# A change to a kernel

A Trainium2 kernel in Tile for eight cores. Each change is traced through the code before it is run; then its result is given, and at the end why.

## The reference

~~~python
import numpy as np
import jax
import jax.numpy as jnp
def _softmax(x, axis=-1):
    return jax.nn.softmax(x, axis=axis)
def _gelu(x):
    return jax.nn.gelu(x, approximate=True)
def _silu(x):
    return jax.nn.silu(x)
def _sigmoid(x):
    return jax.nn.sigmoid(x)
def _layernorm(x, axis=-1, eps=1e-05):
    m = jnp.mean(x, axis=axis, keepdims=True)
    v = jnp.var(x, axis=axis, keepdims=True)
    return (x - m) / jnp.sqrt(v + eps)
def _scatter_add(tgt, idx, src, axis=0):
    return tgt.at[idx].add(src)
def _segment_sum(src, seg, n):
    return jax.ops.segment_sum(src, seg, n)
kernel_name = 'mk_xattn_seq_d1_seqx_r4_30b351'
def setup_float32(seed: int=0):
    np.random.seed(seed)
    _w = jnp.asarray
    def _rec_inputs():
        import jax
        import jax.numpy as jnp
        _rk = jax.random.key(0)
        x = -0.0001233 + 1 * jax.random.normal(jax.random.fold_in(_rk, 1), (128, 128, 320), jnp.float32)
        _lenS = 128 - jax.random.randint(jax.random.fold_in(_rk, 7), (128,), 0, max(1, 128 // 4) + 1, jnp.int32)
        _lenS2 = 128 - jax.random.randint(jax.random.fold_in(_rk, 8), (128,), 0, max(1, 128 // 4) + 1, jnp.int32)
        _ctx_2048P = jax.random.normal(jax.random.fold_in(_rk, 11), (128, 16, 512), jnp.float32)
        _ctx_2048c = jax.random.dirichlet(jax.random.fold_in(_rk, 511), 0.3 * jnp.ones((16,), jnp.float32), (128, 128))
        _ctx_2048t = jnp.einsum('bsk,bkd->bsd', _ctx_2048c, _ctx_2048P)
        _ctx_2048t = _ctx_2048t * jax.lax.rsqrt(jnp.mean(jnp.square(_ctx_2048t)) + 1e-12) * 0.953939
        ctx_2048 = 0.00266749 + 0.998873 * (_ctx_2048t + 0.3 * jax.random.normal(jax.random.fold_in(_rk, 611), (128, 128, 512), jnp.float32))
        return (x, ctx_2048)
    x, ctx_2048 = _rec_inputs()
    def _L0_xattn_setup():
        import jax, jax.numpy as jnp
        import numpy as np
        B, S, C = (2, 1024, 320)
        CA = 512
        HEADS = 20
        HD = C // HEADS
        N_TXT, N_OBJ, N_OTH, N_IP = (77, 4, 4, 16)
        SCALE_OBJ = SCALE_OTH = SCALE_IP = 1.0
        RESCALE = 1.0
        def _heads(x):
            b, l, _ = x.shape
            return x.reshape(b, l, HEADS, HD).transpose(0, 2, 1, 3)
        def _merge(x):
            b, h, l, d = x.shape
            return x.transpose(0, 2, 1, 3).reshape(b, l, h * d)
        def _sdpa(q, k, v):
            scale = 1.0 / np.sqrt(HD).astype(np.float32)
            s = jnp.einsum('bhqd,bhkd->bhqk', q, k) * scale
            p = jax.nn.softmax(s, axis=-1)
            return jnp.einsum('bhqk,bhkd->bhqd', p, v)
        key = jax.random.key(0)
        ks = jax.random.split(key, 16)
        g = lambda k, shp, fan: jax.random.normal(k, shp, jnp.float32) / np.sqrt(fan).astype(np.float32)
        return {'hidden_states': jax.random.normal(ks[0], (B, S, C), jnp.float32), 'encoder_hidden_states': jax.random.normal(ks[1], (B, N_TXT + N_OBJ + N_OTH + N_IP, CA), jnp.float32), 'to_q_w': g(ks[2], (C, C), C), 'to_k_w': g(ks[3], (CA, C), CA), 'to_v_w': g(ks[4], (CA, C), CA), 'to_k_object_w': g(ks[5], (CA, C), CA), 'to_v_object_w': g(ks[6], (CA, C), CA), 'to_k_others_w': g(ks[7], (CA, C), CA), 'to_v_others_w': g(ks[8], (CA, C), CA), 'to_k_ip_w': g(ks[9], (CA, C), CA), 'to_v_ip_w': g(ks[10], (CA, C), CA), 'to_out_w': g(ks[11], (C, C), C), 'to_out_b': jnp.zeros((C,), jnp.float32)}
    _L0_xattn_all = _L0_xattn_setup()
    _L0_xattn_in = {k: v for k, v in _L0_xattn_all.items() if k in ('to_q_w', 'to_k_w', 'to_v_w', 'to_k_object_w', 'to_v_object_w', 'to_k_others_w', 'to_v_others_w', 'to_k_ip_w', 'to_v_ip_w', 'to_out_w', 'to_out_b')}
    del _L0_xattn_all
    return {'x': x, 'ctx_2048': ctx_2048, 'L0_xattn_to_q_w': _L0_xattn_in['to_q_w'], 'L0_xattn_to_k_w': _L0_xattn_in['to_k_w'], 'L0_xattn_to_v_w': _L0_xattn_in['to_v_w'], 'L0_xattn_to_k_object_w': _L0_xattn_in['to_k_object_w'], 'L0_xattn_to_v_object_w': _L0_xattn_in['to_v_object_w'], 'L0_xattn_to_k_others_w': _L0_xattn_in['to_k_others_w'], 'L0_xattn_to_v_others_w': _L0_xattn_in['to_v_others_w'], 'L0_xattn_to_k_ip_w': _L0_xattn_in['to_k_ip_w'], 'L0_xattn_to_v_ip_w': _L0_xattn_in['to_v_ip_w'], 'L0_xattn_to_out_w': _L0_xattn_in['to_out_w'], 'L0_xattn_to_out_b': _L0_xattn_in['to_out_b']}
def reference_float32(x, ctx_2048, L0_xattn_to_q_w, L0_xattn_to_k_w, L0_xattn_to_v_w, L0_xattn_to_k_object_w, L0_xattn_to_v_object_w, L0_xattn_to_k_others_w, L0_xattn_to_v_others_w, L0_xattn_to_k_ip_w, L0_xattn_to_v_ip_w, L0_xattn_to_out_w, L0_xattn_to_out_b):
    import jax
    import jax.numpy as jnp
    def _L0_xattn_ref(hidden_states, encoder_hidden_states, to_q_w, to_k_w, to_v_w, to_k_object_w, to_v_object_w, to_k_others_w, to_v_others_w, to_k_ip_w, to_v_ip_w, to_out_w, to_out_b):
        import jax, jax.numpy as jnp
        import numpy as np
        B, S, C = (2, 1024, 320)
        CA = 512
        HEADS = 20
        HD = C // HEADS
        N_TXT, N_OBJ, N_OTH, N_IP = (77, 4, 4, 16)
        SCALE_OBJ = SCALE_OTH = SCALE_IP = 1.0
        RESCALE = 1.0
        def _heads(x):
            b, l, _ = x.shape
            return x.reshape(b, l, HEADS, HD).transpose(0, 2, 1, 3)
        def _merge(x):
            b, h, l, d = x.shape
            return x.transpose(0, 2, 1, 3).reshape(b, l, h * d)
        def _sdpa(q, k, v):
            scale = 1.0 / np.sqrt(HD).astype(np.float32)
            s = jnp.einsum('bhqd,bhkd->bhqk', q, k) * scale
            p = jax.nn.softmax(s, axis=-1)
            return jnp.einsum('bhqk,bhkd->bhqd', p, v)
        residual = hidden_states
        end = N_TXT
        ehs_txt = encoder_hidden_states[:, :end]
        ehs_obj = encoder_hidden_states[:, end:end + N_OBJ]
        ehs_oth = encoder_hidden_states[:, end + N_OBJ:end + N_OBJ + N_OTH]
        ehs_ip = encoder_hidden_states[:, end + N_OBJ + N_OTH:]
        q = _heads(hidden_states @ to_q_w)
        h_txt = _sdpa(q, _heads(ehs_txt @ to_k_w), _heads(ehs_txt @ to_v_w))
        h_obj = _sdpa(q, _heads(ehs_obj @ to_k_object_w), _heads(ehs_obj @ to_v_object_w))
        h_oth = _sdpa(q, _heads(ehs_oth @ to_k_others_w), _heads(ehs_oth @ to_v_others_w))
        h_ip = _sdpa(q, _heads(ehs_ip @ to_k_ip_w), _heads(ehs_ip @ to_v_ip_w))
        out = _merge(h_txt) + SCALE_OBJ * _merge(h_obj) + SCALE_OTH * _merge(h_oth) + SCALE_IP * _merge(h_ip)
        out = out @ to_out_w + to_out_b
        out = (out + residual) / RESCALE
        return out
    x = _L0_xattn_ref(x, ctx_2048, L0_xattn_to_q_w, L0_xattn_to_k_w, L0_xattn_to_v_w, L0_xattn_to_k_object_w, L0_xattn_to_v_object_w, L0_xattn_to_k_others_w, L0_xattn_to_v_others_w, L0_xattn_to_k_ip_w, L0_xattn_to_v_ip_w, L0_xattn_to_out_w, L0_xattn_to_out_b)
    return x
_drawn_inputs = setup_float32
def setup_float32(seed=0):
    import zlib
    import numpy as np
    out = dict(_drawn_inputs(seed))
    spreads = {'L0_xattn_to_out_b': (0.0, 0.1)}
    factors = {}
    for name, (base, spread) in spreads.items():
        noise = np.random.default_rng([zlib.crc32(name.encode()), seed]).standard_normal(out[name].shape)
        drawn = base * np.exp(spread * noise) if base else spread * noise
        out[name] = jnp.asarray(drawn.astype(out[name].dtype))
    for name, factor in factors.items():
        out[name] = (out[name] * factor).astype(out[name].dtype)
    return out
def setup_inputs():
    return {k: jnp.asarray(v).astype(jnp.bfloat16) for k, v in setup_float32(0).items()}
def reference(**inputs):
    out = reference_float32(**{k: v.astype(jnp.float32) for k, v in inputs.items()})
    return jax.tree.map(lambda v: v.astype(jnp.bfloat16), out)
~~~

## The kernel

This version passes the check below.

~~~python
import contextlib
import itertools
from concourse import mybir, bass
from concourse.libnrt import get_dma_mask_from_physical, logical_to_physical_core_id, PhysicalAddress
from concourse.masks import make_identity
P = 128
BF = mybir.dt.bfloat16
F32 = mybir.dt.float32
AF = mybir.ActivationFunctionType
ALU = mybir.AluOpType
AX = mybir.AxisListType
NB, S, C, CA, H, D = 16, 128, 320, 512, 20, 16
SEGS = [(0, 0, 77, 0), (3, 85, 128, 77)]
NK = 120
PFX = "L0_xattn_to_"
WK = ["k_w", "k_object_w", "k_others_w", "k_ip_w"]
WV = ["v_w", "v_object_w", "v_others_w", "v_ip_w"]
NCHUNK = 8
PER = NB // NCHUNK
NLAND = 4
SEND, STORE = 17, 20
BIG = 2.0 ** 90
PE_SUM, PE_RES = 6, 7
TR, OP, LATE = 13, 15, 8
PTB = (3, 3, 3)
MANUAL = {mybir.EngineType.SP, mybir.EngineType.Pool}
def input_shard_spec():
    return {}
def kernel(tc, ins, outs):
    nc = tc.nc
    x, ctx = ins["x"], ins["ctx_2048"]
    out = outs[0]
    ov = out.rearrange("b q c -> q b c")
    w = {k[len(PFX):]: v for k, v in ins.items() if k.startswith(PFX)}
    NG = NB // 4
    keep = contextlib.ExitStack()
    const = keep.enter_context(tc.sbuf_pool(name="const", bufs=1))
    ps = keep.enter_context(tc.psum_pool(name="ps", bufs=2))
    with (
        keep,
        contextlib.ExitStack() as fast,
    ):
        big = fast.enter_context(tc.sbuf_pool(name="big", bufs=1))
        work = fast.enter_context(tc.sbuf_pool(name="work", bufs=2))
        wq = const.tile([P, 6, C], BF, name="wq")
        wkv = [const.tile([P, 4, 2 * C], BF, name=f"wkv{s}") for s in range(4)]
        wo = const.tile([P, 3, C], BF, name="wo")
        bias = const.tile([P, C], BF, name="bias")
        xTs = [big.tile([P, 5, 256], BF, name=f"xT{g}") for g in range(NG)]
        cTs = [big.tile([P, 4, 512], BF, name=f"cT{g}") for g in range(NG)]
        vaug = [big.tile([P, 4, 4, H, D + 1], BF, name=f"vaug{i}") for i in range(2)]
        st = [big.tile([P, 4, H, D + 1], BF, name=f"st{i}") for i in range(2)]
        wide = lambda j: PER * C + 2 * (j % NLAND == NLAND - 1)
        mine = [big.tile([P, wide(j)], BF, name=f"mine{j}") for j in range(NCHUNK)]
        land = [big.tile([P, 7, wide(j)], BF, name=f"land{j}") for j in range(NLAND)]
        ident = const.tile([P, P], BF, name="ident")
        mk = const.tile([P, 4], F32, name="mk")
        me = const.tile([P, 1], F32, name="me")
        mo = const.tile([P, 1], F32, name="mo")
        rsum = const.tile([P, 4 * H], F32, name="rsum")
        esum = const.tile([P, NB, 3], F32, name="esum")
        ones = const.tile([P, 1], BF, name="ones")
        spsum = ps.tile([P, 2, 512], F32, name="s", tag="s")
        pid = nc.sync.partition_id()
        def load_xT(g):
            src = x[bass.ds(pid * NB + 4 * g, 4)].rearrange("b (i t) c -> (b i) (t c)", t=2)
            nc.sync.dma_start_transpose(out=xTs[g][:], in_=src)
        def load_cT(g):
            nc.sync.dma_start_transpose(out=cTs[g][:], in_=ctx[bass.ds(pid * NB + 4 * g, 4)].rearrange("b s c -> (b s) c"))
        def load_xn(g):
            xn = work.tile([P, 4, C], BF, name="xn")
            nc.sync.dma_start(out=xn[:], in_=x[bass.ds(pid * NB + 4 * g, 4)].rearrange("b q c -> q b c"))
            return xn
        def load_k(eng, s):
            eng.dma_start(out=wkv[s][:, :, 0:C], in_=w[WK[s]].rearrange("(k p) c -> p k c", p=P))
        def load_v(eng, s):
            eng.dma_start(out=wkv[s][:, :, C:2 * C], in_=w[WV[s]].rearrange("(k p) c -> p k c", p=P))
        qw, ow = w["q_w"], w["out_w"]
        nc.scalar.dma_start(out=wq[:, 0:2, :], in_=qw[0:256].rearrange("(k p) c -> p k c", p=P))
        nc.scalar.dma_start(out=wq[0:64, 2, :], in_=qw[256:320])
        nc.scalar.dma_start(out=wq[64:128, 3, :], in_=qw[0:64])
        nc.scalar.dma_start(out=wq[:, 4:6, :], in_=qw[64:320].rearrange("(k p) c -> p k c", p=P))
        load_k(nc.scalar, 0)
        load_xT(0)
        cs = const.tile([NB, 8, CA], BF, name="cs")
        nc.sync.dma_start(out=cs[:], in_=ctx[bass.ds(pid * NB, NB), 77:85, :])
        load_cT(0)
        for i in (3, 1, 2):
            load_k(nc.sync, i)
        for i in (0, 3, 1, 2):
            load_v(nc.sync, i)
        load_xT(1)
        load_cT(1)
        nc.sync.dma_start(out=wo[:, 0:2, :], in_=ow[0:256].rearrange("(k p) c -> p k c", p=P))
        nc.sync.dma_start(out=wo[0:64, 2, :], in_=ow[256:320])
        nc.sync.dma_start(out=wo[64:128, 2, :], in_=ow[256:320])
        nc.sync.dma_start(out=bias[:], in_=w["out_b"][:].unsqueeze(0).to_broadcast([P, C]))
        junk = const.tile([P, 512], BF, name="junk")
        nc.gpsimd.memset(junk[:], 0.0)
        nc.vector.memset(wq[64:128, 2, :], 0.0)
        nc.vector.memset(wq[0:64, 3, :], 0.0)
        nc.gpsimd.memset(mk[:], 1.0)
        nc.gpsimd.memset(rsum[:], 0.0)
        nc.gpsimd.memset(ones[:], 1.0)
        nc.gpsimd.memset(land[-1][:, :, PER * C:], 0.0)
        nc.gpsimd.memset(mine[-1][:, PER * C:], 0.0)
        nc.gpsimd.affine_select(out=mk[:], in_=mk[:], pattern=[[-32, 4]], compare_op=ALU.is_ge, fill=0.0, base=0, channel_multiplier=1)
        nc.gpsimd.affine_select(out=mk[:], in_=mk[:], pattern=[[32, 4]], compare_op=ALU.is_ge, fill=0.0, base=15, channel_multiplier=-1)
        nc.vector.tensor_reduce(out=me[:], in_=mk[:], axis=AX.X, op=ALU.add)
        nc.vector.tensor_scalar(mo[:], me[:], -1.0, 1.0, ALU.mult, ALU.add)
        make_identity(nc, ident[:])
        nc.vector.memset(vaug[0][:], 0.0)
        nc.vector.memset(st[0][:, :, :, D:D + 1], 1.0)
        nc.vector.memset(st[1][:, :, :, D:D + 1], 1.0)
        nc.gpsimd.memset(vaug[1][:], 0.0)
        def misc(shape, dt=F32):
            return ps.tile(shape, dt, name="m", tag="m")
        def proj(g, zs):
            xT, cT = xTs[g], cTs[g]
            if g not in res:
                q = work.tile([P, 5, 256], BF, name="q")
                ke = work.tile([P, 5, 256], BF, name="ke")
                ko = work.tile([P, 5, 256], BF, name="ko")
                kr = work.tile([P, 3, 512], BF, name="kr")
                res[g] = (q, ke, ko, vaug[g % 2], kr)
            q, ke, ko, va, kr = res[g]
            s1 = st[g % 2]
            nz = len(zs)
            nb, z0 = 2 * nz, zs[0]
            bsl = slice(z0, 4, 3 - nz)
            zsl = slice(z0, z0 + nz)
            csl = slice(128 * z0, 128 * (z0 + nz))
            def keys(t, row, a=0, b=NK):
                if isinstance(row, int):
                    return t[:, row, 0:256].rearrange("p (z s) -> p z s", z=2)[:, zsl, a:b]
                return t[:, row, 0:256].rearrange("p n (z s) -> p n z s", z=2)[:, :, zsl, a:b]
            ks = {0: [(0, 0), (1, 1), (2, 2)], 1: [(3, 2), (4, 3), (5, 4)]}
            cv = cT[:].rearrange("p k (b s) -> p k b s", b=4)
            xv = xT[:].rearrange("p k (b i) -> p k b i", b=4)
            def kvproj(col):
                pk = misc([P, nb, 128])
                for s, a, b, o in SEGS:
                    for k in range(4):
                        nc.tensor.matmul(pk[:, :, o:o + b - a], lhsT=wkv[s][:, k, col:col + 128], rhs=cv[:, k, bsl, a:b],
                                         start=k == 0, stop=k == 3)
                return pk
            def kvhalf(pk, i, col):
                for s, a, b, o in SEGS:
                    for k in range(4):
                        for n in range(2):
                            nc.tensor.matmul(pk[64 * n:64 * n + 64, i, :, o:o + b - a], lhsT=wkv[s][:, k, col:col + 64],
                                             rhs=cv[:, k, 2 * n + z0:2 * n + z0 + nz, a:b], start=k == 0, stop=k == 3)
            for m in range(2):
                pq = misc([P, 2, nb, 64])
                for par in range(2):
                    for n, (kw, kx) in enumerate(ks[par]):
                        nc.tensor.matmul(pq[:, par], lhsT=wq[:, kw, m * 128:m * 128 + 128], rhs=xv[:, kx, bsl, :], start=n == 0, stop=n == 2)
                qv = q[:, 2 * m:2 * m + 2, csl].rearrange("p n (b i t) -> p t (n b) i", b=nz, t=2) if nz == 2 else \
                    q[:, 2 * m:2 * m + 2, csl].rearrange("p n (i t) -> p t n i", t=2)
                nc.scalar.copy(qv, pq[:])
                yield
            pq = misc([P, 2, nz, 64])
            for par in range(2):
                for n, (kw, kx) in enumerate(ks[par]):
                    for h in range(2):
                        nc.tensor.matmul(pq[64 * h:64 * h + 64, par], lhsT=wq[:, kw, 256:320],
                                         rhs=xv[:, kx, 2 * h + z0:2 * h + z0 + nz, :], start=n == 0, stop=n == 2)
            nc.scalar.copy(q[:, 4, csl].rearrange("p (b i t) -> p t b i", b=nz, t=2), pq[:])
            yield
            for m in range(2):
                pk = kvproj(128 * m)
                pv_ = pk[:, :, 0:NK].rearrange("p (n b) s -> p n b s", n=2)
                nc.scalar.activation(keys(ke, slice(2 * m, 2 * m + 2)), pv_, AF.Copy, scale=me[:])
                nc.vector.tensor_scalar(keys(ko, slice(2 * m, 2 * m + 2)), pv_, mo[:], None, ALU.mult)
                for dst, src in ((ke, kes), (ko, kos)):
                    nc.gpsimd.tensor_copy(keys(dst, slice(2 * m, 2 * m + 2), NK, P), src[:, m, g, :, zsl, :])
                yield
            pk = misc([P, 2, nz, 128])
            kvhalf(pk, 0, 256)
            kvhalf(pk, 1, C)
            nc.scalar.activation(keys(ke, 4), pk[:, 0, :, 0:NK], AF.Copy, scale=me[:])
            nc.vector.tensor_scalar(keys(ko, 4), pk[:, 0, :, 0:NK], mo[:], None, ALU.mult)
            for dst, src in ((ke, kes), (ko, kos)):
                for n in range(2):
                    rr = slice(64 * n, 64 * n + 64)
                    nc.gpsimd.tensor_copy(keys(dst, 4, NK, P)[rr], src[rr, 2, g, n, zsl, :])
            nc.scalar.copy(keys(kr, 0), pk[:, 1, :, 0:NK])
            yield
            for m in range(2):
                pk = kvproj(384 + 128 * m)
                nc.scalar.copy(kr[:, 1 + m, :].rearrange("p (n z s) -> p n z s", n=2, z=2)[:, :, zsl, 0:NK],
                               pk[:, :, 0:NK].rearrange("p (n b) s -> p n b s", n=2))
                yield
            for z in zs:
                tv = misc([P, 5, 128], BF)
                nc.tensor.transpose(tv[0:NK, 0], kr[:, 0, z * 128:z * 128 + NK], ident[:])
                for n in range(2):
                    c0 = (2 * n + z) * 128
                    for m in range(2):
                        nc.tensor.transpose(tv[0:NK, 1 + 2 * n + m], kr[:, 1 + m, c0:c0 + NK], ident[:])
                nc.vector.tensor_copy(s1[0:NK, z:4:2, 0:4, 0:D], tv[0:NK, 0].rearrange("p (b h d) -> p b h d", b=2, d=D))
                nc.vector.tensor_copy(s1[0:NK, z:4:2, 4:H, 0:D], tv[0:NK, 1:5].rearrange("p (b m) (h d) -> p b (m h) d", b=2, d=D))
                if z == zs[-1]:
                    if zs[0] == 0:
                        for s in (1, 2):
                            nc.sync.dma_start(out=vaug[g % 2][NK + 4 * (s - 1):NK + 4 * s, :, s],
                                              in_=vdram[:, :, :].rearrange("(s t b) h d -> s t b h d", s=2, t=4)[s - 1, :, 4 * g:4 * g + 4])
                    for s, a, b, o in SEGS:
                        nc.sync.dma_start(out=va[o:o + b - a, bsl, s], in_=s1[o:o + b - a, bsl])
                yield
        kes = const.tile([P, 3, NG, 2, 2, 8], BF, name="kes")
        kos = const.tile([P, 3, NG, 2, 2, 8], BF, name="kos")
        vsp = const.tile([P, H, D + 1], BF, name="vsp")
        vdram = nc.dram_tensor("vdram", [P, H, D + 1], BF)
        def specials():
            csT = const.tile([P, 4, P], BF, name="csT")
            tc_ = misc([P, 4, 8, NB], BF)
            for k in range(4):
                for t in range(8):
                    nc.tensor.transpose(tc_[:, k, t], cs[:, t, 128 * k:128 * k + 128], ident[0:NB, 0:NB])
            nc.vector.tensor_copy(csT[:], tc_[:].rearrange("p k t b -> p k (t b)"))
            yield
            pk = misc([P, 3, 8, NB])
            for m in range(3):
                for i in range(2):
                    for k in range(4):
                        for n in ((0,) if m < 2 else (0, 1)):
                            rr = slice(0, 128) if m < 2 else slice(64 * n, 64 * n + 64)
                            nc.tensor.matmul(pk[rr, m, 4 * i:4 * i + 4], lhsT=wkv[1 + i][:, k, 128 * m:min(128 * m + 128, C)],
                                             rhs=csT[:, k, 64 * i:64 * i + 64], start=k == 0, stop=k == 3)
            for dst, msk in ((kes, me), (kos, mo)):
                nc.vector.tensor_scalar(dst[:].rearrange("p m g n z s -> p m (g n z) s"), pk[:].rearrange("p m s b -> p m b s"), msk[:], None, ALU.mult)
            yield
            pw = misc([P, C])
            for k in range(4):
                for i in range(2):
                    nc.tensor.matmul(pw[64 * i:64 * i + 64], lhsT=csT[:, k, 64 * i:64 * i + 64], rhs=wkv[1 + i][:, k, C:2 * C],
                                     start=k == 0, stop=k == 3)
            nc.vector.memset(vsp[:, :, D:D + 1], 1.0)
            nc.vector.tensor_copy(vsp[:, :, 0:D], pw[:].rearrange("p (h d) -> p h d", d=D))
            nc.sync.dma_start(out=vdram[:, :, :], in_=vsp[:])
            yield
        res, pts, xbs, ots, ons, tps = {}, {}, {}, {}, {}, {}
        def s_unit(t, u):
            g, p, n = t // 4, t // 2, t % 2
            z = p % 2
            b = z + 2 * n
            q, ke, ko, va, _ = res[g]
            if u == 1:
                return
            us = (2,) if u == 2 else (0, 1)
            w_ = 256 if u == 2 else 512
            sps = {v: ps.tile([P, 2, 512], F32, name="s", tag="s") for v in us}
            c0 = z * 128
            for m in ((2,) if u == 2 else (0, 1)):
                for e, kk in enumerate((ke, ko)):
                    for v in us:
                        for i in range(2):
                            r = 2 * (n if u == 2 else v) + i
                            rr = slice(32 * r, 32 * r + 32)
                            row = 4 if u == 2 else 2 * m + n
                            cc0 = (2 * (m % 2) + e) * 128
                            nc.tensor.matmul(sps[v][:, i, cc0:cc0 + 128], lhsT=kk[rr, row, c0:c0 + 128],
                                             rhs=q[rr, row, c0:c0 + 128], start=True, stop=True, tile_position=(32 * r, 0))
            for v in us:
                pt = work.tile([P, 2, w_], BF, name=f"pt{v}", bufs=PTB[v])
                nc.scalar.activation(pt[:], sps[v][:, :, 0:w_], AF.Exp, scale=0.25, accum_out=esum[:, t, v:v + 1])
                pts[t, v] = pt
        def pv(t, gi):
            g, p, n = t // 4, t // 2, t % 2
            b = p % 2 + 2 * n
            va = res[g][3]
            if gi == 0:
                ons[p, n] = (work.tile([P, 4, C], BF, name="on", bufs=4), work.tile([P, 4 * H], F32, name="rl", bufs=4))
            on, rl = ons[p, n]
            h0, nh = ((0, 7), (7, 7), (14, 6))[gi]
            o = ps.tile([P, 7, 4, D + 1], F32, name="o", tag="o")
            for j in range(nh):
                h = h0 + j
                m, r, e = h // 8, (h % 8) // 2, h % 2
                pt = pts[t, 2 if m == 2 else r // 2]
                cc0 = (2 * (m % 2) + e) * 128
                nc.tensor.matmul(o[:, j], lhsT=pt[:, r % 2, cc0:cc0 + 128], rhs=va[:, b, :, h, :], start=True, stop=True)
            rv = rl[:, 4 * h0:4 * (h0 + nh)].rearrange("p (h s) -> p h s", s=4)
            nc.vector.reciprocal(rv, o[:, 0:nh, :, D])
            nc.vector.tensor_tensor(on[:].rearrange("p s (h d) -> p h s d", d=D)[:, h0:h0 + nh],
                                    o[:, 0:nh, :, 0:D], rv.unsqueeze(3).to_broadcast([P, nh, 4, D]), ALU.mult)
            if gi == 2 and t < NB - 1:
                nc.gpsimd.tensor_tensor(rsum[:], rsum[:], rl[:], ALU.add)
            elif gi == 2:
                tot = work.tile([P, 3], F32, name="tot", bufs=1)
                for i, part in enumerate((esum[:].rearrange("p b u -> p (b u)"), rsum[:], rl[:])):
                    nc.vector.tensor_reduce(out=tot[:, i:i + 1], in_=part, axis=AX.X, op=ALU.add)
                nc.vector.tensor_tensor(tot[:, 0:1], tot[:, 0:1], tot[:, 1:2], ALU.add)
                nc.vector.tensor_tensor(mine[-1][:, PER * C:PER * C + 1], tot[:, 0:1], tot[:, 2:3], ALU.add)
            if gi == 2 and p < PE_SUM:
                t2 = work.tile([P, 2, C], BF, name="t2")
                nc.gpsimd.tensor_tensor(t2[:], on[:, 0:2], on[:, 2:4], ALU.add)
                os_ = work.tile([P, 1, C], BF, name="os", bufs=4)
                nc.gpsimd.tensor_tensor(os_[:, 0], t2[:, 0], t2[:, 1], ALU.add)
                ons[p, n] = (os_, rl)
        def trans(p):
            ot = work.tile([P, 5, 128], BF, name="ot")
            tp = ps.tile([P, 5, 128], BF, name="s", tag="s")
            for n in range(2):
                src = ons[p, n][0]
                for m in range(2):
                    nc.tensor.transpose(tp[:, 2 * n + m], src[:, 0, m * 128:m * 128 + 128], ident[:])
                nc.tensor.transpose(tp[64 * n:64 * n + 64, 4], src[:, 0, 256:320], ident[:])
            nc.vector.tensor_copy(ot[:], tp[:])
            ots[p] = ot
        def trans_sum(p, n):
            if n == 0:
                ots[p] = work.tile([P, 5, 128], BF, name="ot")
            ot, src = ots[p], ons[p, n][0]
            tp = ps.tile([P, 4, 128], F32, name="s", tag="s")
            for m in range(3):
                w_ = 128 if m < 2 else 64
                dst = tp[:, m] if m < 2 else tp[64 * n:64 * n + 64, 2]
                for k in range(4):
                    nc.tensor.matmul(dst, lhsT=src[:, k, m * 128:m * 128 + w_], rhs=ident[:], start=k == 0, stop=k == 3)
            nc.scalar.copy(ot[:, 2 * n:2 * n + 2], tp[:, 0:2])
            nc.scalar.copy(ot[64 * n:64 * n + 64, 4], tp[64 * n:64 * n + 64, 2])
        def oproj(p, ns=(0, 1)):
            g, z = divmod(p, 2)
            ot = ots[p]
            for n in ns:
                po = misc([P, C])
                rr = slice(64 * n, 64 * n + 64)
                if p >= PE_RES:
                    nc.tensor.matmul(po[:], lhsT=ident[:], rhs=xbs[g][0][:, z + 2 * n], start=True, stop=False)
                    nc.tensor.matmul(po[:], lhsT=ident[:], rhs=bias[:], start=False, stop=False)
                nc.tensor.matmul(po[:], lhsT=ot[:, 2 * n], rhs=wo[:, 0], start=p < PE_RES, stop=False)
                nc.tensor.matmul(po[:], lhsT=ot[:, 2 * n + 1], rhs=wo[:, 1], start=False, stop=False)
                nc.tensor.matmul(po[:], lhsT=ot[rr, 4], rhs=wo[rr, 2], start=False, stop=True)
                dst = mine[p][:, n * C:n * C + C]
                if p < PE_RES:
                    nc.vector.tensor_tensor(dst, po[:], xbs[g][1][:, z + 2 * n], ALU.add)
                else:
                    nc.scalar.copy(dst, po[:])
        def residual_load(g):
            xbs[g] = (load_xn(g), work.tile([P, 4, C], F32, name="xb"))
        def residual(g, z):
            xn, xb = xbs[g]
            nc.gpsimd.tensor_tensor(xb[:, z:z + 3:2], xn[:, z:z + 3:2], bias[:].unsqueeze(1).to_broadcast([P, 2, C]), ALU.add)
        def obatches(r, j):
            b0 = r * NB + 4 * (j // 2) + j % 2
            return ov[:, b0:b0 + 3:2, :]
        def oothers(j, n):
            return out.rearrange("(r b) q c -> q r b c", r=8)[:, 1:8, 4 * (j // 2) + j % 2 + 2 * n, :]
        ENG = [mybir.EngineType.Pool, mybir.EngineType.SP]
        def part(j, n):
            if n is None:
                return j % NLAND, slice(0, PER * C)
            return j % NLAND + n, slice(n * C, n * C + C + 2 * n)
        def send(cc, j, first, n=None):
            k, cols = part(j, n)
            for arm in tc.SwitchCoreId(ENG, n=256):
                r = arm.logical % 8
                if r == 0:
                    if first:
                        cc.wait_entry_barrier(synchronizes=[])
                    dst = obatches(0, j)
                    nc.sync.dma_start(out=dst if n is None else dst[:, n], in_=mine[j][:, 0:PER * C].rearrange("p (n c) -> p n c", c=C) if n is None else mine[j][:, n * C:n * C + C])
                else:
                    ph = logical_to_physical_core_id(arm.logical - r, arm.pa.node_id, trn_type="TRN2")
                    pa = PhysicalAddress.from_phys(ph)
                    mask = get_dma_mask_from_physical(arm.pa.phys, ph)
                    cc.remote_dma(land[j % NLAND][:, r - 1, cols], mine[j][:, cols], remote_sem=cc.sems[k],
                                  pid=pa.pnc, routing_id=pa.rid, dma_engine_mask=mask)
        def store(cc, j, n=None):
            k, cols = part(j, n)
            l = land[j % NLAND]
            for arm in tc.SwitchCoreId(ENG, n=256):
                if arm.logical % 8 == 0:
                    cc.wait_inc(cc.sems[k], 80, acquire=[l[:, :, cols]])
                    for i in range(2) if n is None else (n,):
                        nc.sync.dma_start(out=oothers(j, i), in_=l[:, :, i * C:i * C + C])
        NP = 2 * NG
        todo = {}
        def at(i, f, *a):
            todo.setdefault(i, []).append((f, a))
        for t in range(NB):
            b = 3 * t
            for u in range(3):
                at(b + u, s_unit, t, u)
                at(b + 3 + u, pv, t, u)
        for p in range(NP):
            b = 6 * p
            if p < PE_RES:
                at(b + 4, residual, p // 2, p % 2)
            if p < PE_SUM:
                at(b + TR, trans, p)
                at(b + OP, oproj, p)
            else:
                for n in range(2):
                    at(b + 3 * n + LATE, trans_sum, p, n)
                    at(b + 3 * n + LATE + 1, oproj, p, (n,))
        last = max(todo)
        sched = tc.manual_schedule(engines=MANUAL)
        sched.__enter__()
        def warm(n):
            for _ in range(n):
                nc.tensor.matmul(spsum[:, 0, :], lhsT=junk[:, 0:128], rhs=junk[:], start=True, stop=True)
        warm(14)
        spec = specials()
        for n, _ in enumerate(proj(0, (0,))):
            if n < 3:
                warm(4)
            if n in (1, 2, 6):
                next(spec)
        def gather(cc, j, first):
            if j < PE_SUM:
                at(6 * j + SEND - (j == PE_SUM - 1), send, cc, j, first)
                at(6 * j + (STORE if j < PE_SUM - 2 else SEND + 1 - (j == PE_SUM - 1)), store, cc, j)
            elif j < NCHUNK - 1:
                at(6 * j + LATE + 4, send, cc, j, first)
                at(6 * j + LATE + 6, store, cc, j)
            else:
                for n in range(2):
                    at(6 * j + LATE + 1 + 3 * n, send, cc, j, first, n)
                    at(6 * j + LATE + 1 + 3 * n, store, cc, j, n)
        feed = iter(())
        def run(lo, hi):
            nonlocal feed
            for i in range(lo, hi):
                if i == 0:
                    feed = itertools.chain(proj(0, (1,)), proj(1, (0, 1)))
                if i == 12:
                    feed = proj(2, (0, 1))
                if i in (2, 6):
                    g = 2 + i // 6
                    load_xT(g)
                    load_cT(g)
                    residual_load(g - 2)
                if i == 24:
                    feed = itertools.chain(proj(3, (0,)), proj(3, (1,)))
                if i % 12 == 6 and 12 < i < 12 * NG - 12:
                    residual_load(i // 12 + 1)
                n = {0: 4, 1: 3, 2: 3}.get(i, 1) if i < 12 else 1
                for f, a in todo.get(i, ()):
                    f(*a)
                for _ in range(n):
                    next(feed, None)
        cut = 6 * (NLAND - 1) + STORE + 1
        assert cut <= 6 * NLAND + SEND
        run(0, 12)
        for g in range(NG):
            nc.gpsimd.tensor_copy(land[0][0:1, 0, g:g + 1], xTs[g][0:1, 4, 0:1])
            nc.gpsimd.tensor_copy(land[0][0:1, 0, 8 + g:9 + g], cTs[g][0:1, 3, 0:1])
        with tc.collective(replica_groups=[list(range(8))], shared_outs=[l[:] for l in land], sems=NLAND, alternate_barrier_sems=True) as cc:
            for j in range(NLAND):
                gather(cc, j, j == 0)
            run(12, cut)
        with tc.collective(replica_groups=[list(range(8))], shared_outs=[l[:] for l in land], sems=NLAND + 1, alternate_barrier_sems=True) as cc:
            for j in range(NLAND, NCHUNK):
                gather(cc, j, j == NLAND)
            run(cut, last + 1)
        sched.__exit__(None, None, None)
        tsum = ps.tile([1, 8], F32, name="m", tag="m")
        nc.tensor.matmul(tsum[:, 0:1], lhsT=ones[:], rhs=mine[-1][:, PER * C:PER * C + 1], start=True, stop=True)
        nc.tensor.matmul(tsum[:, 1:8], lhsT=ones[:], rhs=land[-1][:, :, PER * C], start=True, stop=True)
        good = const.tile([1, 8], F32, name="good")
        fine = const.tile([1, 1], F32, name="fine")
        nc.vector.tensor_scalar(good[:], tsum[:], BIG, None, ALU.is_le)
        nc.vector.tensor_reduce(out=fine[:], in_=good[:], axis=AX.X, op=ALU.min)
        fine = nc.values_load(fine[:].bitcast(mybir.dt.int32), min_val=0, max_val=0x3F800000)
        fast.close()
        fb = keep.enter_context(tc.sbuf_pool(name="fb", bufs=1))
        with tc.If(fine == 0):
            exact(nc, tc, fb, ps, x, ctx, out, wq, wkv, wo, bias, ident, me, mo)
def exact(nc, tc, fb, ps, x, ctx, out, wq, wkv, wo, bias, ident, me, mo):
    segs = [(0, 77), (77, 81), (81, 85), (85, 128)]
    cm = fb.tile([P, 4, 4, P], BF, name="cm")
    nc.vector.memset(cm[:], 0.0)
    def misc(shape, dt=F32):
        return ps.tile(shape, dt, name="m", tag="m")
    with tc.For_i(0, 8 * NB) as b:
        xn = fb.tile([P, C], BF, name="xn")
        cn = fb.tile([P, CA], BF, name="cn")
        nc.sync.dma_start(out=xn[:], in_=x[bass.ds(b, 1)].rearrange("b q c -> q (b c)"))
        nc.sync.dma_start(out=cn[:], in_=ctx[bass.ds(b, 1)].rearrange("b s c -> s (b c)"))
        tp = misc([P, 8, P], BF)
        width = (P, P, C - 2 * P)
        for m, w_ in enumerate(width):
            nc.tensor.transpose(tp[0:w_, m], xn[:, P * m:P * m + w_], ident[:])
        for k in range(4):
            nc.tensor.transpose(tp[:, 3 + k], cn[:, P * k:P * k + P], ident[:])
        xT = fb.tile([P, 3, P], BF, name="xT")
        cT = fb.tile([P, 4, P], BF, name="cT")
        nc.vector.tensor_copy(xT[:, 0:2], tp[:, 0:2])
        nc.vector.tensor_copy(xT[0:64, 2], tp[0:64, 2])
        nc.vector.tensor_copy(cT[:], tp[:, 3:7])
        for s, (a, e) in enumerate(segs):
            nc.vector.tensor_copy(cm[:, s, :, a:e], cT[:, :, a:e])
        q = fb.tile([P, 3, P], BF, name="q")
        kk = [fb.tile([P, 3, P], BF, name=f"kk{i}") for i in range(2)]
        for m, w_ in enumerate(width):
            pq = misc([P, 2, P])
            for k, h_ in enumerate(width):
                nc.tensor.matmul(pq[0:w_, 0], lhsT=wq[0:h_, k, P * m:P * m + w_], rhs=xT[0:h_, k], start=k == 0, stop=k == 2)
            for s, (a, e) in enumerate(segs):
                for k in range(4):
                    nc.tensor.matmul(pq[0:w_, 1, a:e], lhsT=wkv[s][:, k, P * m:P * m + w_], rhs=cT[:, k, a:e], start=k == 0, stop=k == 3)
            nc.vector.tensor_copy(q[0:w_, m], pq[0:w_, 0])
            for i, msk in enumerate((me, mo)):
                nc.vector.tensor_scalar(kk[i][0:w_, m], pq[0:w_, 1], msk[0:w_], None, ALU.mult)
        pv = misc([P, C])
        for i, (s, k) in enumerate(itertools.product(range(4), range(4))):
            nc.tensor.matmul(pv[:], lhsT=cm[:, s, k], rhs=wkv[s][:, k, C:2 * C], start=i == 0, stop=i == 15)
        vn = fb.tile([P, C], BF, name="vn")
        nc.vector.tensor_copy(vn[:], pv[:])
        on = fb.tile([P, C], BF, name="on")
        for u, (ms, v) in enumerate((((0, 1), 0), ((0, 1), 1), ((2,), 0))):
            G = 2 * len(ms)
            sp = ps.tile([P, 2, 512], F32, name="s", tag="s")
            for m in ms:
                for e in range(2):
                    for i in range(2):
                        r = 2 * v + i
                        rr = slice(32 * r, 32 * r + 32)
                        c0 = (2 * (m % 2) + e) * P
                        nc.tensor.matmul(sp[:, i, c0:c0 + P], lhsT=q[rr, m], rhs=kk[e][rr, m], start=True, stop=True, tile_position=(32 * r, 0))
            sv = sp[:, :, 0:G * P].rearrange("p i (g k) -> p i g k", k=P)
            mx = fb.tile([P, 2, G, 4], F32, name=f"mx{u}")
            den = fb.tile([P, 2, G, 4], F32, name=f"den{u}")
            ex = fb.tile([P, 2, G, P], F32, name=f"ex{u}")
            pn = fb.tile([P, 2, G, P], BF, name=f"pn{u}")
            for s, (a, e) in enumerate(segs):
                nc.vector.tensor_reduce(out=mx[:, :, :, s], in_=sv[:, :, :, a:e], axis=AX.X, op=ALU.max)
                for i in range(2):
                    nc.vector.tensor_tensor(ex[:, i, :, a:e], sv[:, i, :, a:e], mx[:, i, :, s:s + 1].to_broadcast([P, G, e - a]), ALU.subtract)
            nc.scalar.activation(ex[:], ex[:], AF.Exp, scale=0.25)
            for s, (a, e) in enumerate(segs):
                nc.vector.tensor_reduce(out=den[:, :, :, s], in_=ex[:, :, :, a:e], axis=AX.X, op=ALU.add)
            nc.vector.reciprocal(den[:], den[:])
            for s, (a, e) in enumerate(segs):
                for i in range(2):
                    nc.vector.tensor_tensor(pn[:, i, :, a:e], ex[:, i, :, a:e], den[:, i, :, s:s + 1].to_broadcast([P, G, e - a]), ALU.mult)
            pt = ps.tile([P, 2 * G, P], BF, name="s", tag="s")
            for i in range(2):
                for h in range(G):
                    nc.tensor.transpose(pt[:, G * i + h], pn[:, i, h], ident[:])
            pb = fb.tile([P, 2 * G, P], BF, name=f"pb{u}")
            nc.vector.tensor_copy(pb[:], pt[:])
            po = misc([P, 2 * G, D])
            for i in range(2):
                for h in range(G):
                    head = 8 * ms[h // 2] + 2 * (2 * v + i) + h % 2
                    nc.tensor.matmul(po[:, G * i + h], lhsT=pb[:, G * i + h], rhs=vn[:, D * head:D * head + D], start=True, stop=True)
                    nc.vector.tensor_copy(on[:, D * head:D * head + D], po[:, G * i + h])
        tq = misc([P, 3, P], BF)
        oT = fb.tile([P, 3, P], BF, name="oT")
        for m, w_ in enumerate(width):
            nc.tensor.transpose(tq[0:w_, m], on[:, P * m:P * m + w_], ident[:])
            nc.vector.tensor_copy(oT[0:w_, m], tq[0:w_, m])
        py = misc([P, C])
        for k, h_ in enumerate(width):
            nc.tensor.matmul(py[:], lhsT=oT[0:h_, k], rhs=wo[0:h_, k], start=k == 0, stop=k == 2)
        xb = fb.tile([P, C], F32, name="xb")
        y = fb.tile([P, C], BF, name="y")
        nc.vector.tensor_tensor(xb[:], xn[:], bias[:], ALU.add)
        nc.vector.tensor_tensor(y[:], py[:], xb[:], ALU.add)
        nc.sync.dma_start(out=out[bass.ds(b, 1)].rearrange("b q c -> q (b c)"), in_=y[:])
~~~

## The check

Each version is built for the chip and then run in the instruction-level simulator with its race detector on. The run must end, and the outputs must be finite and agree with the reference within bounds. A version can fail by a data race, a semaphore race, a deadlock, NaN or inf, wrong values, a read of memory that it has not written, or a refusal by the build. The simulator fills memory that was never written with NaN and refuses most reads of bytes that still belong to an earlier tile. Tile gives a tile its slot at its first write; tiles of one tag take their slots in the order in which the code first writes them, while other ready work may be reordered; a deadlock over slots is found when the kernel is built.

## Change 1, to the kernel above

~~~diff
--- before.py
+++ after.py
@@ -361,13 +361,16 @@
                     if first:
                         cc.wait_entry_barrier(synchronizes=[])
                     dst = obatches(0, j)
-                    nc.sync.dma_start(out=dst if n is None else dst[:, n], in_=mine[j][:, 0:PER * C].rearrange("p (n c) -> p n c", c=C) if n is None else mine[j][:, n * C:n * C + C])
+                    if n != 1:
+                        nc.sync.dma_start(out=dst if n is None else dst[:, n], in_=mine[j][:, 0:PER * C].rearrange("p (n c) -> p n c", c=C) if n is None else mine[j][:, n * C:n * C + C])
                 else:
                     ph = logical_to_physical_core_id(arm.logical - r, arm.pa.node_id, trn_type="TRN2")
                     pa = PhysicalAddress.from_phys(ph)
                     mask = get_dma_mask_from_physical(arm.pa.phys, ph)
                     cc.remote_dma(land[j % NLAND][:, r - 1, cols], mine[j][:, cols], remote_sem=cc.sems[k],
                                   pid=pa.pnc, routing_id=pa.rid, dma_engine_mask=mask)
+        def own_last():
+            nc.sync.dma_start(out=obatches(0, NCHUNK - 1)[:, 1], in_=mine[-1][:, C:2 * C])
         def store(cc, j, n=None):
             k, cols = part(j, n)
             l = land[j % NLAND]
@@ -420,6 +423,7 @@
                 for n in range(2):
                     at(6 * j + LATE + 1 + 3 * n, send, cc, j, first, n)
                     at(6 * j + LATE + 1 + 3 * n, store, cc, j, n)
+                at(6 * j + LATE + 5, own_last)
         feed = iter(())
         def run(lo, hi):
             nonlocal feed
~~~

### Trace

1. The diff, in order. Hunk 1: in `send`, the rank 0 arm's `nc.sync.dma_start` from `mine[j]` to `out` now runs only `if n != 1`. Also in hunk 1: a new function `own_last` copies `mine[-1][:, C:2 * C]` to `obatches(0, NCHUNK - 1)[:, 1]` on the SP queue, outside any core switch. Hunk 2: in `gather`, for the last chunk only, `at(6 * j + LATE + 5, own_last)` is registered. No tag, semaphore, PSUM bank or tile is added.

2. Which sends lose a copy? `gather` passes `n` only in the `else` branch, j = 7. For j = 0 to 6, `n` is None and `n != 1` holds, so the copy of both batches stays. For j = 7, n = 0, the copy of `mine[7][:, 0:320]` stays. For j = 7, n = 1, rank 0 issues nothing in its arm. The entry barrier wait depends on `first`, which is `j == NLAND`, so false at j = 7; no wait goes with the copy. The `store` arms of ranks 1 to 7 are equally empty bodies, and the remote sends and their `cc.sems[k]` counts of 80 are unchanged. That part closes.

3. Are the moved operands the same bytes? `obatches(0, 7)` gives b0 = 0 + 4*3 + 1 = 13, slice 13:16:2, thus batches 13 and 15; `[:, 1]` is batch 15. The shape is [128, 320]. The source columns 320:640 of `mine[7]` also form [128, 320] in BF, the dtype of both sides. This is a plain SBUF to DRAM copy from SP, which the Trainium skill (DMA: Bandwidth & Descriptors) allows. Tile would order it after `oproj(7, (1,))`. The operands are legal.

4. Does running `own_last` on all cores damage rank 0's output? `input_shard_spec` is empty, and results of ranks 1 to 7 reach `out` only by landing in rank 0's `land` followed by a rank 0 store. That structure treats `out` as each core's own buffer, so a copy on ranks 1 to 7 would touch their own `out`. This matters only if the call is traced at all, which the next step tests.

5. When is `own_last` called? j = 7 gives 6*7 + 8 + 5 = 55. `run(lo, hi)` loops over `range(lo, hi)` and takes `todo.get(i, ())`. The final call is `run(cut, last + 1)`. `last = max(todo)` is evaluated before either collective block, so before any `gather` has added entries.

6. The value of `last`. From the t loop, t = 15 has b = 45: `s_unit` reaches 47 and `pv` reaches 45 + 3 + 2 = 50. From the p loop: p = 5 has `trans` at 43 and `oproj` at 45; p = 6 ends at 36 + 3 + 8 + 1 = 48; p = 7 has `trans_sum` at 50 and 53, `oproj` at 51 and 54. `residual` is at 40 at most. Hence last = 54 and the final run is range(cut, 55), with cut = 18 + 20 + 1 = 39.

7. Do the other late entries fit? j = 7, n = 0: send and store at 51. n = 1: both at 42 + 8 + 1 + 3 = 54, still inside and appended behind `oproj` at 54. Index 55 is outside. No later call to `run` follows; `sched.__exit__` and the `tsum` check come next. `own_last` is therefore never called, and no instruction is emitted for it.

8. Does anything else write batch 15 on rank 0? `oothers` slices ranks 1:8 of `(r b)`, thus batches 16 and up. `obatches(0, j)` for j = 6 covers 12 and 14; for j = 5 it covers 9 and 11; for j = 7, n = 0 only 13. The `exact` loop writes all 128 batches, but only under `tc.If(fine == 0)`. For ordinary inputs each sum is at most 2^90, so `good` holds 1.0 everywhere, `fine` reads 0x3F800000 and the block is skipped.

9. The consequence is that `out[15]`, 128 x 320 elements, is never written on rank 0. Memory never written is filled with NaN, so the output is not finite there. Nothing in the kernel reads `out`, so no instruction faults first; no wait is missing an increment, so the run ends.

10. Ranking: the unwritten batch 15 is certain on every schedule, since the call is lost in the Python loop. The core-wide copy of step 4 never exists. The forecast is a run that completes with NaN in output batch 15; a zero-filled output buffer would instead show as wrong values.

Verdict before the run: it produces NaN or inf (chance of passing: 3 in 100).

### Result

The version gave wrong values.

~~~text
AssertionError: relative error 8.907016e-02 > 2e-2
assert 0.08907016494046187 < 0.02
~~~

## Trying a fix

Steps 5 to 7 found it: `own_last` sits at 55, past the final `range(39, 55)`. The message's 0.08907 is near sqrt(1/128) = 0.0884, what one missing batch of 128 gives. The repair must register the call at 54, behind `oproj`, `send` and `store`.

~~~diff
--- before.py
+++ after.py
@@ -424,5 +424,5 @@
                     at(6 * j + LATE + 1 + 3 * n, send, cc, j, first, n)
                     at(6 * j + LATE + 1 + 3 * n, store, cc, j, n)
-                at(6 * j + LATE + 5, own_last)
+                at(6 * j + LATE + 4, own_last)
         feed = iter(())
         def run(lo, hi):
~~~

Index 54 is inside the last run, and the entry is appended after `oproj(7, (1,))`, so `mine[7]` is complete before batch 15 is copied. The new risk is that all eight cores now execute the copy: a race would follow if `out` were one shared buffer. The fallback `exact` also writes `out` on every core, which suggests private buffers. No semaphore count or slot changes, so a pass is likely. Chance of passing: 88 in 100.

The patched version passed the check.

The pass confirms that a call at 54 is traced and that batch 15 arrives; the patched version was not run on a chip. The patch cures the fault and gives up nothing, since only the range's end follows 54. "The repair must register the call at 54" is too strong: ending the last `run` at `last + 2` would also reach 55. "The fallback `exact` also writes `out` on every core" is too wide as well: `exact` is built for every core, but its body runs only on a core whose own `fine` is 0, so in an ordinary run it writes nothing. That the eight cores' `out` buffers are private stays unproven.

## Why change 1 failed

A Python loop emits only the entries that its range visits, and `max(todo)` is a number fixed when it is taken; a later `at` does not raise it. Before the change, the copy of batch 15 sat in the rank 0 arm of `send`, whose last key, 54, was inside the range.

The rule comes from the Python code alone. A chip would be harmed too: the built program has no copy for batch 15, so that part of `out` keeps whatever it held.

The trace in hindsight. Steps 5 to 8 reach the cause.

Step 9 went wrong. It said "Memory never written is filled with NaN, so the output is not finite there", and so assumed that the stated fill covers the DRAM output as the comparison reads it. The run ended with a finite relative error, which disagrees with that assumption. The printed kernel does not show how an output buffer is initialised. Step 10 named the zero-filled case as wrong values but ranked it second. Had step 9 put a number on that case, the square root of one batch's share against the bound 2e-2, it would have shown that a single missing batch is enough to fail as wrong values.

Step 4 infers from the structure that `out` is private to each core. The patched version runs `own_last` on all cores at 54 and passes, which fits that but does not prove it.

To carry over. When a change moves a call into a Python-built schedule, check that its key lies in a range that has still to run, with the bounds as they were computed, here `last = max(todo)` before the later `at` calls. For an output slice that is never written, weigh finite wrong values as well as NaN, and estimate the error from the missing share.
